# A change to a kernel

A Trainium2 kernel in Tile. Each change is traced through the code before it is run; then its result is given, and at the end why.

## The kernel

This version passes the check below. Parts that the changes do not touch are left out, as marked.

~~~python
from bisect import insort
from contextlib import ExitStack
from itertools import chain
import concourse.bass as bass
import concourse.tile as tile
from concourse import mybir
from concourse.bass import ds, ts
from concourse.masks import make_identity
from concourse._compat import with_exitstack
F32 = mybir.dt.float32
AF = mybir.ActivationFunctionType
ALU = mybir.AluOpType
AX = mybir.AxisListType
PSUM = bass.MemoryType.PSUM
P = 128
B, L, C = 16, 256, 256
NH, DH = 16, 16
WIN, SHIFT = 128, 64
HID = 1024
TOPK = 16
NCC = C // P
NT = L // P
NHC = HID // P
QSCALE = 0.25
EPS0, EPS1 = 1e-6, 1e-5
TAKEN = -(2.0 ** 126)
NW = 32
SWITCH, ISSUE = 0.1, 0.1
OWN = {"PE": 0.0, "DVE": 0.13, "ACT": 0.1, "POOL": 0.05, "SP": 0.0}
LAG = {"PE": 0.22, "DVE": 0.14, "ACT": 0.18, "POOL": 0.1, "SP": 0.2}
# ... lines 31 to 55 stand in the diff
                    continue
                same = [k for k in {*buf.writers, *buf.readers} if key is None or k is None or k == key]
                for k in same:
                    if k in buf.writers:
                        o.after.add(buf.writers[k])
                    if how == "w":
                        o.after.update(buf.readers.get(k, ()))
        for how, items in (("r", r), ("w", w)):
            for item in items:
                buf, key = item if isinstance(item, tuple) else (item, None)
                if how == "r":
                    buf.readers.setdefault(key, []).append(o)
                else:
                    if key is None:
                        buf.writers, buf.readers = {}, {}
                    buf.writers[key] = o
                    buf.readers[key] = []
        o.after.discard(o)
        for p in o.after:
            p.before.append(o)
        o.waits = len(o.after)
        self.ops.append(o)
        return o
    def order(self):
# ... lines 80 to 88 left out
        free = {e: 0.0 for e in ("PE", "DVE", "ACT", "POOL", "SP")}
        mode = None
        slots = {k: [(0.0, n) for n in range(len(v))] for k, v in self.tiles.items()}
        ready = {e: [] for e in free}
        for o in self.ops:
            if not o.waits:
                insort(ready[o.eng], (o.due, o.n, 0.0, o))
        done, open_users = [], {}
        while len(done) < len(self.ops):
            best = None
            for e, queue in ready.items():
# ... lines 100 to 124 left out
                first = min(f[0] for f in found)
                pick = min((f for f in found if f[0] <= first + NEAR), key=lambda f: f[1:3])
                if best is None or pick[0] < best[0]:
                    best = pick
            if best is None:
                raise RuntimeError(f"stuck after {len(done)} of {len(self.ops)} pieces: "
                                   f"{ {e: [(q[1], [b.kind for b in q[3].uses if b.slot is None]) for q in v[:5]] for e, v in ready.items()} }")
            start, _, n, at, o = best
# ... lines 133 to 139 stand in the diff
            for b in o.takes:
                b.slot = slots[b.kind].pop(0)[1]
                given[b.kind] += 1
                open_users[b] = len(b.users)
            for b in o.uses:
                open_users[b] -= 1
                if not open_users[b]:
                    insort(slots[b.kind], (max(u.end for u in b.users), b.slot))
# ... lines 148 to 154 stand in the diff
        return done
    def run(self):
        for o in self.order():
            for b in o.takes:
                b.t = self.tiles[b.kind][b.slot]
            o.emit()
@with_exitstack
def pixart_two_blocks(ctx: ExitStack, tc: tile.TileContext, i: dict, out: bass.AP):
# ... lines 163 to 309 stand in the diff
        "x": (5, [P, NT, C]), "cx": (3, [P, NT, C]), "st": (4, [P, NT, 6]), "mv": (4, [P, NT, 2]), "xn": (2, [P, NT, C]),
        "xT": (3, [P, NCC, L]), "q": (2, [P, NCC, L]), "q2": (2, [P, NCC, 2, L]),
        "k2": (4, [P, NCC, 2, L]), "v": (4, [P, NT, NH, NW]), "gate": (3, [P, 2, C]), "nm": (4, [P, P]), "nmT": (2, [P, L]),
        "top": (8, [P, 2, TOPK]), "ntop": (8, [P, 2]), "rest": (5, [P, 2, L]), "prT": (5, [P, 2, L]),
        "pTT": (5, [P, 4, P]), "pTO": (5, [P, 4, P]), "tr": (3, [P, 16, NW]), "rec": (3, [P, 16]), "on": (3, [P, 16, DH]),
        "oT": (2, [P, NCC, L]), "gated": (1, [P, NT, C]), "ma": (3, [P, L]), "mb": (3, [P, L]), "h": (12, [P, L]),
    }
    tiles = {k: [sb.tile(s, F32, name=f"{k}{n}") for n in range(c)] for k, (c, s) in shapes.items()}
    for kind, count in (("W", 8),):
        tiles[kind] = [ps.tile([P, 512], F32, name=f"{kind}{n}") for n in range(count)]
# ... lines 320 to 323 left out
    plan = Plan(tiles)
    op = plan.op
    def rolled(ap, b):
        return ((ap[b, SHIFT:SHIFT + P], slice(0, P), 0), (ap[b, SHIFT + P:L], slice(0, L - P - SHIFT), 1),
                (ap[b, 0:SHIFT], slice(P - SHIFT, P), 1))
    def heads_of(ap):
        return ap.rearrange("p (h d) -> p h d", d=DH)
    def load_x(b):
        x = Buf("x")
# ... lines 333 to 364 stand in the diff
            nc.gpsimd.tensor_tensor(m, m, neg_half, ALU.pow)
        op("POOL", 1.02, scales, r=[mv], w=[mv])
        for t in range(NT):
            op("POOL", 0.53, lambda t=t: nc.gpsimd.tensor_scalar(
                xn.t[:, t, :], x.t[:, t, :], mv.t[:, t, 0:1], mv.t[:, t, 1:2], ALU.subtract, ALU.mult),
               r=[x, mv], w=[(xn, t)])
        return xn
    def turned(x, also):
        w = Buf("W")
        def emit():
# ... lines 375 to 410 stand in the diff
        w = product(xT, wt, n0, [y])
        for m in range(NCC):
# ... lines 413 to 420 stand in the diff
    def values(xT, wt, n0):
        v, w = Buf("v"), Buf("W")
# ... lines 423 to 431 stand in the diff
    def probs_turned(pr, scale):
        w, pT = Buf("W"), Buf("pTT")
        def emit():
# ... lines 435 to 447 stand in the diff
            on.t[:, ds(first, n // NW), :], tr.t[:, :n // NW, 0:DH], rec.t[:, :n // NW].unsqueeze(2).to_broadcast([P, n // NW, DH]), ALU.mult),
           r=[tr, rec], w=[(on, first)])
    def turned_back(on, oT, m, q0, nq):
        op("DVE", 0.07 + nq * 0.00117, lambda: nc.vector.transpose(
            oT.t[:, m, ds(q0, nq)], on.t[:, :2 * nq // NW].rearrange("p (a q) d -> p q a d", a=2)), r=[on], w=[(oT, (m, q0))])
    def projected(oT, wt):
        pp = Buf("W")
# ... lines 455 to 462 stand in the diff
        def all_of_them():
            for piece in pieces:
                for j, s in zip(groups, banks):
                    emit(slice(32 * j, 32 * j + 32), s.t, *piece)
        made = op("PE", cost, all_of_them, r=r, w=banks, also=also, mode=32, after=after)
        return banks, made
    def weighted(pTs, v, m, pieces, cost):
        po = Buf("W")
        def emit():
            for a, kt, part, q0, nq, first, last in pieces:
                for j, pT in enumerate(pTs):
                    nc.tensor.matmul(po.t[ds(NW * j, NW), ds(q0, nq)], v.t[:, kt, 8 * m + 2 * j + a, :],
                                     pT.t.rearrange("p n q -> p (n q)")[:, ds(part, nq)], start=first, stop=last)
        op("PE", cost, emit, r=[*pTs, v], w=[po], mode=33)
        return po
    def maxima(banks, nm, groups, cols):
        for j, s in enumerate(banks):
            op("DVE", 0.61, lambda j=j, s=s: nc.vector.tensor_reduce(
                nm.t[:, ds(j, groups, step=4)], s.t.rearrange("p (g k) -> p g k", g=groups), AX.X, ALU.max, negate=True),
               r=[s], w=[(nm, j)])
    def lower(nms, q2, chunks):
        w, nmT = Buf("W"), Buf("nmT")
        rows = 8 * len(chunks)
        def emit():
            for t, nm in enumerate(nms):
                nc.tensor.transpose(w.t[:, ts(t, P)], nm.t, ident)
        op("PE", 0.28, emit, r=nms, w=[w], also=[nmT], mode=128)
        op("ACT", 0.32, lambda: nc.scalar.copy(nmT.t[:rows, :], w.t[:rows, :L]), r=[w], w=[nmT])
        def send():
# ... lines 492 to 504 stand in the diff
        v = values(xT, w_qkv, 2 * C)
        oT = Buf("oT")
        nms = [Buf("nm") for t in range(NT)]
        for t in range(NT):
# ... lines 509 to 515 stand in the diff
            on, pTs = Buf("on"), [Buf("pTO") for j in range(4)]
# ... lines 517 to 534 stand in the diff
        oT = Buf("oT")
        for m in range(NCC):
            for t in range(NT):
                pTs = []
                for jj in range(4 // TG):
                    due = b + (2 * m + t) / 4 + jj / (16 / TG)
                    plan.due = due - TG / 32
# ... lines 542 to 548 stand in the diff
                        plan.due = due + n / 32
                        found.append(topk_begun(s, top))
                    for n, f in enumerate(found):
# ... lines 552 to 575 stand in the diff
        op("ACT", 0.72, exps, r=[s, ntop], w=[pr])
        return top, rest, pr
    def topk_ended(top, rest, pr):
# ... lines 579 to 631 stand in the diff
            nms = [Buf("nm") for t in range(NT)]
# ... lines 633 to 639 stand in the diff
            on = Buf("on")
            for a in range(2):
# ... lines 642 to 650 stand in the diff
        op("DVE", 0.62, lambda: nc.vector.tensor_tensor(
            x.t.rearrange("p t c -> p (t c)"), x.t.rearrange("p t c -> p (t c)"), pp.t, ALU.add), r=[x, pp], w=[x])
# ... lines 653 to 659 stand in the diff
        total, gone = sum(o.cost for o in pieces), 0.0
# ... lines 661 to 675 stand in the diff
            topk_attention(xs[b], *ready.pop(b), b)
        first = len(plan.ops)
        if b + 1 < B:
            before(b + 1)
        stage(first, b + AHEAD[0], b + AHEAD[1])
        first = len(plan.ops)
        if b:
            plan.tag = ("mlp", b - 1)
# ... lines 684 to 694 left out
_OUTS = [((B, L, C), 'float32')]
def kernel(**inputs):
# ... lines 697 to 707 left out
    shape, dtype = _OUTS[0]
# ... lines 709 to 713 left out
~~~

## The check

Each version is built for the chip and then run in the instruction-level simulator with its race detector on. The run must end, and the outputs must be finite and agree with the reference within bounds. A version can fail by a data race, a semaphore race, a deadlock, NaN or inf, wrong values, a read of memory that it has not written, or a refusal by the build. The simulator fills memory that was never written with NaN and refuses most reads of bytes that still belong to an earlier tile. Tile gives a tile its slot at its first write; tiles of one tag take their slots in the order in which the code first writes them, while other ready work may be reordered; a deadlock over slots is found when the kernel is built.

## Change 1, to the kernel above

~~~diff
--- before.py
+++ after.py
@@ -31,25 +31,30 @@
 LOOK, NEAR, MODE_DUE = 100, 0.22, 0.1
 TG, KEEP = 4, 0.1
 AHEAD, AFTER = (-0.2, 0.61), (0.08, 1.33)
+LN_ACT = ()
+TH1 = 0
+GATE_ACT = ()
+ADD_ACT = 0
 LOOSE = ("W",)
 class Buf:
-    def __init__(self, kind):
-        self.kind, self.t, self.slot, self.rank = kind, None, None, None
+    def __init__(self, kind, t=None):
+        self.kind, self.t, self.slot, self.rank = kind, t, None, None
         self.writers, self.readers, self.users = {}, {}, []
 class Op:
-    __slots__ = ("tag", "eng", "cost", "emit", "due", "mode", "takes", "uses", "after", "before", "waits", "start", "end", "n")
+    __slots__ = ("tag", "eng", "cost", "hold", "own", "emit", "due", "mode", "takes", "uses", "after", "before", "waits", "start", "end", "n")
 class Plan:
     def __init__(self, tiles):
         self.tiles, self.ops, self.due, self.tag = tiles, [], 0.0, None
-    def op(self, eng, cost, emit, r=(), w=(), also=(), mode=None, after=()):
+    def op(self, eng, cost, emit, r=(), w=(), also=(), mode=None, after=(), hold=None, own=None):
         o = Op()
+        o.hold, o.own = cost if hold is None else hold, OWN[eng] if own is None else own
         o.eng, o.cost, o.emit, o.mode, o.n = eng, cost, emit, mode, len(self.ops)
         o.due, o.tag = self.due, self.tag
         o.after, o.before, o.takes, o.uses = {*after}, [], [], []
         for how, items in (("r", r), ("w", w), ("a", also)):
             for item in items:
                 buf, key = item if isinstance(item, tuple) else (item, None)
-                if o not in buf.users:
+                if buf.kind is not None and o not in buf.users:
                     buf.users.append(o)
                     o.uses.append(buf)
                 if how == "a":
@@ -133,7 +138,7 @@
             o.start = start
             ready[o.eng].remove((o.due, o.n, at, o))
             o.end = start + o.cost + LAG[o.eng]
-            free[o.eng] = start + (ISSUE if o.eng == "SP" else o.cost)
+            free[o.eng] = start + o.hold
             if o.eng == "PE":
                 mode = o.mode
             o.takes = [b for b in o.uses if b.slot is None]
@@ -148,7 +153,7 @@
             for s in o.before:
                 s.waits -= 1
                 if not s.waits:
-                    at = max(p.end - (LAG[p.eng] - OWN[p.eng] if p.eng == s.eng else 0.0) for p in s.after)
+                    at = max(p.end - (LAG[p.eng] - p.own if p.eng == s.eng else 0.0) for p in s.after)
                     insort(ready[s.eng], (s.due, s.n, at, s))
             done.append(o)
         self.span = max(free.values())
@@ -163,147 +168,21 @@
     nc = tc.nc
     const = ctx.enter_context(tc.tile_pool(name="const", bufs=1))
     dram = ctx.enter_context(tc.tile_pool(name="dram", bufs=1, space=bass.MemoryType.DRAM))
-    early = ExitStack()
-    ps_t = early.enter_context(tc.tile_pool(name="ps_t", bufs=2, space=PSUM))
-    ps_g = early.enter_context(tc.tile_pool(name="ps_g", bufs=2, space=PSUM))
+    def fixed(name, shape):
+        return Buf(None, const.tile(shape, F32, name=name))
     ident = const.tile([P, P], F32, name="ident")
     make_identity(nc, ident)
-    even = const.tile([P, 1], F32, name="even")
-    odd = const.tile([P, 1], F32, name="odd")
     neg_half = const.tile([P, NT], F32, name="neg_half")
     nc.gpsimd.memset(neg_half, -0.5)
+    masks = const.tile([P, 2], F32, name="masks")
+    qmasks = const.tile([P, 2], F32, name="qmasks")
+    ones = const.tile([P, 2], F32, name="ones")
     by_head = ident.rearrange("p (g two d) -> p g two d", two=2, d=DH)
-    nc.vector.tensor_reduce(even, by_head[:, :, 0, :], AX.XY, ALU.add)
-    nc.vector.tensor_reduce(odd, by_head[:, :, 1, :], AX.XY, ALU.add)
-    col_of, rows = {}, 0
-    with tc.tile_pool(name="bias_rows", bufs=1) as brp:
-        names = ["L0_xcond_b_ada", "L0_xcond_b_qkv", "L0_xcond_b_q", "L0_xcond_b_kv", "L0_xcond_b_m1",
-                 "L1_xcond_bq", "L1_xcond_bkv", "L1_xcond_bss_q", "L1_xcond_bss_kv"]
-        total = sum(i[n].shape[0] // P for n in names)
-        brows = brp.tile([total, P], F32, name="brows")
-        for n in names:
-            k = i[n].shape[0] // P
-            nc.sync.dma_start(brows[rows:rows + k, :], i[n].rearrange("(r p) -> r p", p=P))
-            col_of[n] = rows
-            rows += k
-        pb = ps_t.tile([P, 512], F32, tag="t", name="pb")
-        nc.tensor.transpose(pb[:, :total], brows, ident[:total, :total])
-        bcol = const.tile([P, total], F32, name="bcol")
-        nc.vector.tensor_copy(bcol, pb[:, :total])
-    def col(name, chunk):
-        c = col_of[name] + chunk
-        return bcol[:, c:c + 1]
-    masks = const.tile([P, 2], F32, name="masks")
-    nc.vector.tensor_copy(masks[:, 0:1], even)
-    nc.vector.tensor_copy(masks[:, 1:2], odd)
-    qmasks = const.tile([P, 2], F32, name="qmasks")
-    nc.vector.tensor_scalar(qmasks, masks, QSCALE, None, ALU.mult)
-    ones = const.tile([P, 2], F32, name="ones")
     by_pair = ident.rearrange("p (g c) -> p g c", c=2 * DH)
     for par in range(2):
+        nc.vector.tensor_reduce(masks[:, par:par + 1], by_head[:, :, par, :], AX.XY, ALU.add)
         nc.vector.tensor_reduce(ones[:, par:par + 1], by_pair[:, :, DH * (1 - par):DH * (1 - par) + 1], AX.XY, ALU.add)
-    qbias, kbias = {}, {}
-    for kind, qn, kn, k0 in (("self", "L0_xcond_b_qkv", "L0_xcond_b_qkv", 2), ("topk", "L0_xcond_b_q", "L0_xcond_b_kv", 0),
-                             ("last", "L1_xcond_bq", "L1_xcond_bkv", 0)):
-        qb = const.tile([P, 2, NCC], F32, name=f"qb_{kind}")
-        kb = const.tile([P, 2, NCC], F32, name=f"kb_{kind}")
-        for par in range(2):
-            nc.vector.tensor_scalar(qb[:, par, :], bcol[:, ds(col_of[qn], NCC)],
-                                    QSCALE if kind == "topk" else qmasks[:, par:par + 1], None, ALU.mult)
-            nc.vector.tensor_scalar(kb[:, par, :], bcol[:, ds(col_of[kn] + k0, NCC)], masks[:, par:par + 1],
-                                    0.0 if kind == "topk" else ones[:, par:par + 1], ALU.mult, ALU.add)
-        qbias[kind], kbias[kind] = qb, kb
-    half = const.tile([P, 2 * NHC], F32, name="half")
-    nc.vector.tensor_scalar(half, bcol[:, ds(col_of["L0_xcond_b_m1"], 2 * NHC)], 0.5, None, ALU.mult)
-    def weight(name, eng):
-        w = i[name]
-        k, n = w.shape
-        t = const.tile([P, k // P, n], F32, name=f"w_{name}")
-        eng.dma_start(t, w.rearrange("(c p) n -> p c n", p=P))
-        return t
-    last_row = const.tile([P, C], F32, name="last_row")
-    ada_shift = const.tile([P, 3, NCC, B], F32, name="ada_shift")
-    ada_scale = const.tile([P, 3, NCC, B], F32, name="ada_scale")
-    ss_scale = {s: const.tile([P, NCC, B], F32, name=f"ss_scale_{s}") for s in ("q", "kv")}
-    ss_bias = {s: const.tile([P, NCC, B], F32, name=f"ss_bias_{s}") for s in ("q", "kv")}
-    gates_dram = dram.tile([B, 3, 2, C], F32, name="gates_dram")
-    with tc.tile_pool(name="cond", bufs=1) as cp:
-        cond = cp.tile([B, C], F32, name="cond")
-        nc.scalar.dma_start(cond, i["cond_1024"])
-        w_ada = cp.tile([P, NCC, 9 * C], F32, name="w_ada")
-        for c in range(NCC):
-            (nc.sync, nc.scalar)[c].dma_start(w_ada[:, c, :], i["L0_xcond_w_ada"][c * P:(c + 1) * P, :])
-        w_qkv = weight("L0_xcond_w_qkv", nc.sync)
-        w_so = weight("L0_xcond_w_so", nc.sync)
-        w_co = weight("L0_xcond_w_co", nc.sync)
-        w1_p = weight("L1_xcond_Wp", nc.sync)
-        w_ss = {}
-        for s, n in (("q", "L1_xcond_Wss_q"), ("kv", "L1_xcond_Wss_kv")):
-            w_ss[s] = cp.tile([P, NCC, 2 * C], F32, name=f"w_ss_{s}")
-            nc.gpsimd.dma_start(w_ss[s], i[n].rearrange("(c p) n -> p c n", p=P))
-        nc.gpsimd.dma_start(last_row, i["L1_xcond_bp"].partition_broadcast(P))
-        b_gate = cp.tile([B, 3, C], F32, name="b_gate")
-        b_proj = cp.tile([B, 3, C], F32, name="b_proj")
-        for g, n in enumerate(("L0_xcond_b_so", "L0_xcond_b_co", "L0_xcond_b_m2")):
-            off = (3 * g + 2) * C
-            nc.gpsimd.dma_start(b_gate[:, g, :], i["L0_xcond_b_ada"][off:off + C].partition_broadcast(B))
-            nc.gpsimd.dma_start(b_proj[:, g, :], i[n].partition_broadcast(B))
-        scond = cp.tile([B, C], F32, name="scond")
-        nc.scalar.activation(scond, cond, AF.Tanh, scale=0.5)
-        nc.vector.scalar_tensor_tensor(scond, scond, 1.0, cond, ALU.add, ALU.mult)
-        nc.vector.tensor_scalar(scond, scond, 0.5, None, ALU.mult)
-        pc = ps_t.tile([P, 512], F32, tag="t", name="pc")
-        for c in range(NCC):
-            nc.tensor.transpose(pc[:, ts(c, B)], scond[:, ts(c, P)], ident[:B, :B])
-        condT = cp.tile([P, NCC, B], F32, name="condT")
-        nc.vector.tensor_copy(condT.rearrange("p c b -> p (c b)"), pc[:, :NCC * B])
-        def columns(dst, w, first, bias0, plus_one):
-            pm = ps_g.tile([P, 512], F32, tag="g", name="pm")
-            for m in range(NCC):
-                for c in range(NCC):
-                    nc.tensor.matmul(pm[:, ts(m, B)], w[:, c, ds((first + m) * P, P)], condT[:, c, :],
-                                     start=c == 0, stop=c == NCC - 1)
-            for m in range(NCC):
-                b = bcol[:, bias0 + first + m:bias0 + first + m + 1]
-                if plus_one:
-                    nc.vector.tensor_scalar(dst[:, m, :], pm[:, ts(m, B)], b, 1.0, ALU.add, ALU.add)
-                else:
-                    nc.vector.tensor_scalar(dst[:, m, :], pm[:, ts(m, B)], b, None, ALU.add)
-        for g in range(3):
-            columns(ada_shift[:, g], w_ada, 6 * g, col_of["L0_xcond_b_ada"], False)
-            columns(ada_scale[:, g], w_ada, 6 * g + 2, col_of["L0_xcond_b_ada"], True)
-        for s in ("q", "kv"):
-            columns(ss_scale[s], w_ss[s], 0, col_of[f"L1_xcond_bss_{s}"], True)
-            columns(ss_bias[s], w_ss[s], 2, col_of[f"L1_xcond_bss_{s}"], False)
-        value_bias = {}
-        for kind, n, k0, w in (("self", "L0_xcond_b_qkv", 4, w_so), ("topk", "L0_xcond_b_kv", 2, w_co),
-                               ("last", "L1_xcond_bkv", 2, w1_p)):
-            bv = cp.tile([P, NCC, P], F32, name=f"bv_{kind}")
-            nc.vector.tensor_copy(bv, bcol[:, ds(col_of[n] + k0, NCC)].unsqueeze(2).to_broadcast([P, NCC, P]))
-            pv = ps_g.tile([P, 512], F32, tag="g", name="pv")
-            for c in range(NCC):
-                nc.tensor.matmul(pv[:, :C], bv[:, c, :], w[:, c, :], start=c == 0, stop=c == NCC - 1)
-            if kind == "last":
-                nc.vector.tensor_tensor(last_row, pv[:, :C], last_row, ALU.add)
-            else:
-                g = ("self", "topk").index(kind)
-                nc.vector.tensor_tensor(b_proj[:, g, :], pv[:B, :C], b_proj[:, g, :], ALU.add)
-        grow = cp.tile([B, 3, 2, C], F32, name="grow")
-        for g in range(3):
-            pg = ps_g.tile([P, 512], F32, tag="g", name="pg")
-            for c in range(NCC):
-                nc.tensor.matmul(pg[:B, :C], condT[:, c, :], w_ada[:, c, ds((3 * g + 2) * C, C)],
-                                 start=c == 0, stop=c == NCC - 1)
-            nc.vector.tensor_tensor(grow[:, g, 0, :], pg[:B, :C], b_gate[:, g, :], ALU.add)
-            nc.vector.tensor_tensor(grow[:, g, 1, :], grow[:, g, 0, :], b_proj[:, g, :], ALU.mult)
-        nc.sync.dma_start(gates_dram, grow)
-    w_kv = weight("L0_xcond_w_kv", nc.sync)
-    w_q = weight("L0_xcond_w_q", nc.sync)
-    w_m1 = weight("L0_xcond_w_m1", nc.sync)
-    w_m2 = weight("L0_xcond_w_m2", nc.sync)
-    w1_q = weight("L1_xcond_Wq", nc.sync)
-    w1_kv = weight("L1_xcond_Wkv", nc.sync)
-    early.close()
+    nc.vector.tensor_scalar(qmasks, masks, QSCALE, None, ALU.mult)
     sb = ctx.enter_context(tc.tile_pool(name="sb", bufs=1))
     ps = ctx.enter_context(tc.tile_pool(name="ps", bufs=1, space=PSUM))
     shapes = {
@@ -333,32 +212,44 @@
         def emit():
             for src, parts, t in rolled(i["x"], b):
                 nc.sync.dma_start(x.t[parts, t, :], src)
-        op("SP", 3.0, emit, w=[x])
+        op("SP", 3.0, emit, w=[x], hold=1.5)
         return x
     def load_cx(b):
         cx = Buf("cx")
-        op("SP", 3.0, lambda: nc.sync.dma_start(cx.t, i["ctx_1024"][b].rearrange("(t p) c -> p t c", p=P)), w=[cx])
+        op("SP", 3.0, lambda: nc.sync.dma_start(cx.t, i["ctx_1024"][b].rearrange("(t p) c -> p t c", p=P)), w=[cx], hold=0.7)
         return cx
     def gate(x, b, g):
         row = Buf("gate")
-        op("SP", 3.0, lambda: nc.sync.dma_start(row.t, gates_dram[b, g].partition_broadcast(P)), w=[row])
+        op("SP", 3.0, lambda: nc.sync.dma_start(row.t, gates[g].t[b].partition_broadcast(P)),
+           r=[gates[g]], w=[row], hold=0.5)
         op("POOL", 1.3, lambda: nc.gpsimd.tensor_tensor(
             x.t, x.t, row.t[:, 1, :].unsqueeze(1).to_broadcast([P, NT, C]), ALU.add), r=[x, row], w=[x])
         return row
-    def add_gated(x, pp, row):
+    def add_gated(x, pp, row, name):
         gated = Buf("gated")
-        op("DVE", 0.62, lambda: nc.vector.tensor_tensor(
+        if name in GATE_ACT:
+            op("ACT", 0.48, lambda: nc.scalar.copy(gated.t.rearrange("p t c -> p (t c)"), pp.t), r=[pp], w=[gated])
+            op("POOL", 1.25, lambda: nc.gpsimd.tensor_tensor(gated.t, gated.t, row.t[:, 0, :].unsqueeze(1).to_broadcast([P, NT, C]), ALU.mult), r=[gated, row], w=[gated])
+        else:
+          op("DVE", 0.62, lambda: nc.vector.tensor_tensor(
             gated.t, pp.t.rearrange("p (t c) -> p t c", t=NT), row.t[:, 0, :].unsqueeze(1).to_broadcast([P, NT, C]),
             ALU.mult), r=[pp, row], w=[gated])
         op("POOL", 1.25, lambda: nc.gpsimd.tensor_tensor(x.t, x.t, gated.t, ALU.add), r=[x, gated], w=[x])
-    def normalized(x, eps):
+    def normalized(x, eps, name):
         st, mv, xn = Buf("st"), Buf("mv"), Buf("xn")
         def stats():
             for t in range(NT):
                 nc.vector.bn_stats(st.t[:, t, :], x.t[:, t, :])
             for t in range(NT):
                 nc.vector.bn_aggr(mv.t[:, t, 0:2], st.t[:, t, :])
-        op("DVE", 0.9, stats, r=[x], w=[st, mv])
+        if name in LN_ACT:
+            for t in range(NT):
+                op("ACT", 0.5, lambda t=t: nc.scalar.activation(xn.t[:, t, :], x.t[:, t, :], AF.Identity, accum_out=mv.t[:, t, 0:1]), r=[x], w=[(mv, t), (xn, t)])
+            op("POOL", 0.35, lambda: nc.gpsimd.tensor_scalar(mv.t[:, :, 0], mv.t[:, :, 0], -1 / C, None, ALU.mult), r=[mv], w=[mv])
+            for t in range(NT):
+                op("ACT", 0.6, lambda t=t: nc.scalar.activation(xn.t[:, t, :], x.t[:, t, :], AF.Square, bias=mv.t[:, t, 0:1], accum_out=mv.t[:, t, 1:2]), r=[x, (mv, t)], w=[(mv, t), (xn, t)])
+        else:
+            op("DVE", 0.9, stats, r=[x], w=[st, mv])
         def scales():
             m = mv.t[:, :, 1]
             nc.gpsimd.tensor_scalar(m, m, eps, None, ALU.add)
@@ -375,36 +266,36 @@
             for c in range(NCC):
                 for t in range(NT):
                     nc.tensor.transpose(w.t[:, ds(c * L + t * P, P)], x.t[:, t, ts(c, P)], ident)
-        op("PE", 0.5, emit, r=[x], w=[w], also=also, mode=128)
+        op("PE", 0.47, emit, r=[x], w=[w], also=also, mode=128)
         return w
-    def channel_major(x, scale=None, bias=None, b=0):
+    def channel_major(x, g=None, b=0):
         xT = Buf("xT")
         w = turned(x, [xT])
-        if scale is None:
+        if g is None:
             op("ACT", 0.5, lambda: nc.scalar.copy(xT.t.rearrange("p c l -> p (c l)"), w.t), r=[w], w=[xT])
             return xT
         def emit():
             for c in range(NCC):
                 nc.scalar.activation(xT.t[:, c, :], w.t[:, ts(c, L)], AF.Identity,
-                                     bias=bias[:, c, b:b + 1], scale=scale[:, c, b:b + 1])
-        op("ACT", 0.92, emit, r=[w], w=[xT])
+                                     bias=ada["shift", g].t[:, c, b:b + 1], scale=ada["scale", g].t[:, c, b:b + 1])
+        op("ACT", 0.92, emit, r=[w, ada["shift", g], ada["scale", g]], w=[xT])
         return xT
     def product(xT, wt, n0, also):
         w = Buf("W")
         def emit():
             for m in range(2):
                 for c in range(NCC):
-                    nc.tensor.matmul(w.t[:, ts(m, L)], wt[:, c, ds(n0 + m * P, P)], xT.t[:, c, :],
+                    nc.tensor.matmul(w.t[:, ts(m, L)], wt.t[:, c, ds(n0 + m * P, P)], xT.t[:, c, :],
                                      start=c == 0, stop=c == NCC - 1)
-        op("PE", 1.73, emit, r=[xT], w=[w], also=also, mode=128)
+        op("PE", 1.73, emit, r=[xT, wt], w=[w], also=also, mode=128)
         return w
     def queries(xT, wt, kind):
         q = Buf("q")
         w = product(xT, wt, 0, [q])
         def emit():
             for m in range(NCC):
-                nc.scalar.activation(q.t[:, m, :], w.t[:, ts(m, L)], AF.Identity, bias=qbias[kind][:, 0, m:m + 1], scale=QSCALE)
-        op("ACT", 0.73, emit, r=[w], w=[q])
+                nc.scalar.activation(q.t[:, m, :], w.t[:, ts(m, L)], AF.Identity, bias=qbias[kind].t[:, 0, m:m + 1], scale=QSCALE)
+        op("ACT", 0.73, emit, r=[w, qbias[kind]], w=[q])
         return q
     def by_parity(xT, wt, n0, kind, buf, scale, bias):
         y = Buf(buf)
@@ -413,8 +304,8 @@
             def emit(m=m):
                 for par in range(2):
                     nc.scalar.activation(y.t[:, m, par, :], w.t[:, ts(m, L)], AF.Identity,
-                                         bias=bias[kind][:, par, m:m + 1], scale=scale[:, par:par + 1])
-            op("ACT", 0.9, emit, r=[w], w=[(y, m)])
+                                         bias=bias[kind].t[:, par, m:m + 1], scale=scale[:, par:par + 1])
+            op("ACT", 0.9, emit, r=[w, bias[kind]], w=[(y, m)])
         return y
     def keys(xT, wt, n0, kind):
         return by_parity(xT, wt, n0, kind, "k2", masks, kbias)
@@ -423,9 +314,9 @@
         def emit():
             for t in range(NT):
                 for c in range(NCC):
-                    nc.tensor.matmul(w.t[:, ts(t, C)], xT.t[:, c, ts(t, P)], wt[:, c, ds(n0, C)],
+                    nc.tensor.matmul(w.t[:, ts(t, C)], xT.t[:, c, ts(t, P)], wt.t[:, c, ds(n0, C)],
                                      start=c == 0, stop=c == NCC - 1)
-        op("PE", 1.73, emit, r=[xT], w=[w], also=[v], mode=128)
+        op("PE", 1.73, emit, r=[xT, wt], w=[w], also=[v], mode=128)
         op("ACT", 0.5, lambda: nc.scalar.copy(v.t[:, :, :, 0:DH], w.t.rearrange("p (t h d) -> p t h d", t=NT, d=DH)),
            r=[w], w=[v])
         return v
@@ -435,13 +326,13 @@
             flat = pr.t.rearrange("p a k -> p (a k)")
             for n in range(4):
                 nc.tensor.transpose(w.t[:, ts(n, P)], flat[:, ts(n, P)], ident)
-        op("PE", 0.5, emit, r=[pr], w=[w], also=[pT], mode=128)
+        op("PE", 0.47, emit, r=[pr], w=[w], also=[pT], mode=128)
         flat = lambda: pT.t.rearrange("p n q -> p (n q)")
         op("ACT", 0.5, lambda: nc.scalar.activation(flat(), w.t, AF.Copy, scale=scale), r=[w], w=[pT])
         return pT
     def divided(po, on, first, n):
         tr, rec = Buf("tr"), Buf("rec")
-        op("DVE", 0.07 + n * 0.00133, lambda: nc.vector.transpose(
+        op("DVE", 0.13 + n * 0.0012, lambda: nc.vector.transpose(
             tr.t[:, :n // NW].rearrange("p q d -> p (q d)"), po.t[:, :n]), r=[po], w=[tr])
         op("DVE", 0.16, lambda: nc.vector.reciprocal(rec.t[:, :n // NW], tr.t[:, :n // NW, DH]), r=[tr], w=[rec])
         op("POOL", 0.06 + n * 0.0013, lambda: nc.gpsimd.tensor_tensor(
@@ -455,8 +346,8 @@
         def emit():
             for t in range(NT):
                 for c in range(NCC):
-                    nc.tensor.matmul(pp.t[:, ts(t, C)], oT.t[:, c, ts(t, P)], wt[:, c, :], start=c == 0, stop=c == NCC - 1)
-        op("PE", 1.73, emit, r=[oT], w=[pp], mode=128)
+                    nc.tensor.matmul(pp.t[:, ts(t, C)], oT.t[:, c, ts(t, P)], wt.t[:, c, :], start=c == 0, stop=c == NCC - 1)
+        op("PE", 1.73, emit, r=[oT, wt], w=[pp], mode=128)
         return pp
     def four(pieces, emit, cost, r, also=(), after=(), groups=range(4)):
         banks = [Buf("W") for j in groups]
@@ -492,13 +383,129 @@
             for n, m in enumerate(chunks):
                 for a in range(2):
                     nc.sync.dma_start(q2.t[DH * (1 - a)::NW, m, a, :], nmT.t[ds(8 * n + 4 * a, 4), :])
-        op("SP", 2.2, send, r=[nmT], w=[(q2, m) for m in chunks])
+        op("SP", 2.2, send, r=[nmT], w=[(q2, m) for m in chunks], hold=0.4 * len(chunks) * 2)
     def exponentials(banks, pTs):
         for s, pT in zip(banks, pTs):
             op("ACT", 0.5, lambda s=s, pT=pT: nc.scalar.activation(pT.t.rearrange("p n q -> p (n q)"), s.t, AF.Exp),
                r=[s], w=[pT])
+    bias_names = ["L0_xcond_b_qkv", "L0_xcond_b_ada", "L0_xcond_b_q", "L0_xcond_b_kv", "L0_xcond_b_m1",
+                  "L1_xcond_bq", "L1_xcond_bkv", "L1_xcond_bss_q", "L1_xcond_bss_kv"]
+    col_of, total = {}, 0
+    for n in bias_names:
+        col_of[n] = total
+        total += i[n].shape[0] // P
+    bcol = fixed("bcol", [P, total])
+    half = fixed("half", [P, 2 * NHC])
+    qbias = {k: fixed(f"qb_{k}", [P, 2, NCC]) for k in ("self", "topk", "last")}
+    kbias = {k: fixed(f"kb_{k}", [P, 2, NCC]) for k in ("self", "topk", "last")}
+    weights = {n: fixed(f"w_{n}", [P, i[n].shape[0] // P, i[n].shape[1]]) for n in (
+        "L0_xcond_w_qkv", "L0_xcond_w_so", "L0_xcond_w_q", "L0_xcond_w_kv", "L0_xcond_w_co", "L0_xcond_w_m1", "L0_xcond_w_m2",
+        "L1_xcond_Wq", "L1_xcond_Wkv", "L1_xcond_Wp")}
+    w_qkv, w_so, w_q, w_kv, w_co, w_m1, w_m2, w1_q, w1_kv, w1_p = weights.values()
+    ada = {(how, g): fixed(f"ada_{how}_{g}", [P, NCC, B]) for how in ("shift", "scale") for g in (0, 1, 2, "q", "kv")}
+    condT = fixed("condT", [P, NCC, B])
+    last_row = fixed("last_row", [P, C])
+    gates = [Buf(None, dram.tile([B, 2, C], F32, name=f"gates_{g}")) for g in range(3)]
+    def col(name, chunk):
+        c = col_of[name] + chunk
+        return bcol.t[:, c:c + 1]
+    def load_weight(n):
+        buf, k = weights[n], i[n].shape[0] * i[n].shape[1] / 256
+        op("SP", 2.0 + 0.0026 * k, lambda: nc.sync.dma_start(buf.t, i[n].rearrange("(c p) n -> p c n", p=P)), w=[buf],
+           hold=max(0.5, 0.0026 * k))
+    def biases_loaded():
+        rows = Buf("h")
+        def emit():
+            for n in bias_names:
+                k = i[n].shape[0] // P
+                nc.sync.dma_start(rows.t[col_of[n]:col_of[n] + k, :P], i[n].rearrange("(r p) -> r p", p=P))
+        op("SP", 4.7, emit, w=[rows], hold=2.7)
+        return rows
+    def biases(rows):
+        w = Buf("W")
+        op("PE", 0.2, lambda: nc.tensor.transpose(w.t[:, :total], rows.t[:total, :P], ident[:total, :total]), r=[rows], w=[w], mode=128)
+        op("DVE", 0.2, lambda: nc.vector.tensor_copy(bcol.t, w.t[:, :total]), r=[w], w=[bcol])
+    def attention_biases(kind, qn, kn, k0):
+        def emit():
+            for par in range(2):
+                nc.vector.tensor_scalar(qbias[kind].t[:, par, :], bcol.t[:, ds(col_of[qn], NCC)],
+                                        QSCALE if kind == "topk" else qmasks[:, par:par + 1], None, ALU.mult)
+                nc.vector.tensor_scalar(kbias[kind].t[:, par, :], bcol.t[:, ds(col_of[kn] + k0, NCC)], masks[:, par:par + 1],
+                                        0.0 if kind == "topk" else ones[:, par:par + 1], ALU.mult, ALU.add)
+        op("DVE", 0.65, emit, r=[bcol], w=[qbias[kind], kbias[kind]])
+    def conditioned():
+        y, sy, w = Buf("h"), Buf("h"), Buf("W")
+        op("SP", 2.0, lambda: nc.sync.dma_start(y.t[:B, :], i["cond_1024"]), w=[y], hold=0.4)
+        op("ACT", 1.7, lambda: nc.scalar.activation(sy.t[:B, :], y.t[:B, :], AF.Tanh, scale=0.5), r=[y], w=[sy])
+        def silu():
+            nc.vector.scalar_tensor_tensor(sy.t[:B, :], sy.t[:B, :], 1.0, y.t[:B, :], ALU.add, ALU.mult)
+            nc.vector.tensor_scalar(sy.t[:B, :], sy.t[:B, :], 0.5, None, ALU.mult)
+        op("DVE", 0.8, silu, r=[y, sy], w=[sy])
+        def emit():
+            for c in range(NCC):
+                nc.tensor.transpose(w.t[:, ts(c, B)], sy.t[:B, ts(c, P)], ident[:B, :B])
+        op("PE", 0.3, emit, r=[sy], w=[w], mode=128)
+        op("DVE", 0.2, lambda: nc.vector.tensor_copy(condT.t.rearrange("p c b -> p (c b)"), w.t[:, :NCC * B]), r=[w], w=[condT])
+    def ada_piece(src):
+        w = Buf("rest")
+        op("SP", 2.7, lambda: nc.sync.dma_start(w.t, src.rearrange("(c p) n -> p c n", p=P)), w=[w], hold=0.7)
+        return w
+    def ada_columns(dst, src, bias, chunk, plus_one):
+        w, pm = ada_piece(src), Buf("W")
+        def emit():
+            for m in range(NCC):
+                for c in range(NCC):
+                    nc.tensor.matmul(pm.t[:, ts(m, B)], w.t[:, c, ts(m, P)], condT.t[:, c, :], start=c == 0, stop=c == NCC - 1)
+        op("PE", 1.7, emit, r=[w, condT], w=[pm], mode=128)
+        def out_of_it():
+            for m in range(NCC):
+                if plus_one:
+                    nc.vector.tensor_scalar(dst.t[:, m, :], pm.t[:, ts(m, B)], col(bias, chunk + m), 1.0, ALU.add, ALU.add)
+                else:
+                    nc.vector.tensor_scalar(dst.t[:, m, :], pm.t[:, ts(m, B)], col(bias, chunk + m), None, ALU.add)
+        op("DVE", 0.32, out_of_it, r=[pm, bcol], w=[dst])
+    def value_bias(n, k0, w):
+        bv, pv = Buf("h"), Buf("W")
+        rep = lambda: bv.t.rearrange("p (c q) -> p c q", c=NCC)
+        op("DVE", 0.35, lambda: nc.vector.tensor_copy(
+            rep(), bcol.t[:, ds(col_of[n] + k0, NCC)].unsqueeze(2).to_broadcast([P, NCC, P])), r=[bcol], w=[bv])
+        def emit():
+            for c in range(NCC):
+                nc.tensor.matmul(pv.t[:, :C], rep()[:, c, :], w.t[:, c, :], start=c == 0, stop=c == NCC - 1)
+        op("PE", 0.86, emit, r=[bv, w], w=[pv], mode=128)
+        return pv
+    def gate_rows(g, proj, value=None):
+        rows = Buf("gate")
+        off = (3 * g + 2) * C
+        def emit():
+            nc.sync.dma_start(rows.t[:B, 0, :], i["L0_xcond_b_ada"][off:off + C].partition_broadcast(B))
+            nc.sync.dma_start(rows.t[:B, 1, :], i[proj].partition_broadcast(B))
+        op("SP", 3.0, emit, w=[rows], hold=1.0)
+        w, pg = ada_piece(i["L0_xcond_w_ada"][:, off:off + C]), Buf("W")
+        if value:
+            pv = value_bias(*value)
+            op("DVE", 0.34, lambda: nc.vector.tensor_tensor(rows.t[:B, 1, :], pv.t[:B, :C], rows.t[:B, 1, :], ALU.add), r=[pv, rows], w=[rows])
+        def product():
+            for c in range(NCC):
+                nc.tensor.matmul(pg.t[:B, :C], condT.t[:, c, :], w.t[:, c, :], start=c == 0, stop=c == NCC - 1)
+        op("PE", 0.86, product, r=[w, condT], w=[pg], mode=128)
+        def both():
+            nc.vector.tensor_tensor(rows.t[:B, 0, :], pg.t[:B, :C], rows.t[:B, 0, :], ALU.add)
+            nc.vector.tensor_tensor(rows.t[:B, 1, :], rows.t[:B, 0, :], rows.t[:B, 1, :], ALU.mult)
+        op("DVE", 0.75, both, r=[pg, rows], w=[rows])
+        op("SP", 2.5, lambda: nc.sync.dma_start(gates[g].t, rows.t[:B]), r=[rows], w=[gates[g]], hold=0.5)
+    def ada_of(g):
+        for how, n in (("shift", 3 * g), ("scale", 3 * g + 1)):
+            ada_columns(ada[how, g], i["L0_xcond_w_ada"][:, n * C:(n + 1) * C], "L0_xcond_b_ada", n * NCC, how == "scale")
+    def ss_of(s):
+        for how, n in (("scale", 0), ("shift", 1)):
+            ada_columns(ada[how, s], i[f"L1_xcond_Wss_{s}"][:, n * C:(n + 1) * C], f"L1_xcond_bss_{s}", n * NCC, how == "scale")
+    def last_bias():
+        op("SP", 2.5, lambda: nc.sync.dma_start(last_row.t, i["L1_xcond_bp"].partition_broadcast(P)), w=[last_row], hold=0.5)
+        pv = value_bias("L1_xcond_bkv", 2, w1_p)
+        op("DVE", 0.34, lambda: nc.vector.tensor_tensor(last_row.t, pv.t[:, :C], last_row.t, ALU.add), r=[pv, last_row], w=[last_row])
     def self_attention(x, b):
-        xT = channel_major(normalized(x, EPS0), ada_scale[:, 0], ada_shift[:, 0], b)
+        xT = channel_major(normalized(x, EPS0, "self"), 0, b)
         row = gate(x, b, 0)
         q2 = by_parity(xT, w_qkv, 0, "self", "q2", qmasks, qbias)
         k2 = keys(xT, w_qkv, C, "self")
@@ -509,7 +516,7 @@
             banks, _ = four([(2 * m + a, m, a) for m in range(NCC) for a in range(2)],
                             lambda rows, s, n, m, a, t=t: nc.tensor.matmul(
                                 s[:, ts(n, P)], q2.t[rows, m, a, ts(t, P)], k2.t[rows, m, a, ts(t, P)], start=True, stop=True),
-                            0.95, [q2, k2], [nms[t]])
+                            0.88, [q2, k2], [nms[t]])
             maxima(banks, nms[t], 4, 4)
         lower(nms, q2, range(NCC))
         for m in range(NCC):
@@ -517,18 +524,18 @@
             banks, _ = four([(2 * a + t, a, t) for a in range(2) for t in range(NT)],
                             lambda rows, s, n, a, t, m=m: nc.tensor.matmul(
                                 s[:, ts(n, P)], k2.t[rows, m, a, ts(t, P)], q2.t[rows, m, a, ts(t, P)], start=True, stop=True),
-                            0.95, [(q2, m), (k2, m)], pTs)
+                            0.88, [(q2, m), (k2, m)], pTs)
             exponentials(banks, pTs)
             po = weighted(pTs, v, m, [(a, t, (2 * a + t) * P, (2 * a + t) * P, P, True, True)
-                                      for a in range(2) for t in range(NT)], 0.5)
+                                      for a in range(2) for t in range(NT)], 0.88)
             divided(po, on, 0, 512)
             turned_back(on, oT, m, 0, L)
-        add_gated(x, projected(oT, w_so), row)
+        add_gated(x, projected(oT, w_so), row, "self")
     def topk_prepared(x, cx, b):
         cT = channel_major(cx)
         k2 = keys(cT, w_kv, 0, "topk")
         v = values(cT, w_kv, C)
-        xT = channel_major(normalized(x, EPS0), ada_scale[:, 1], ada_shift[:, 1], b)
+        xT = channel_major(normalized(x, EPS0, "topk"), 1, b)
         row = gate(x, b, 1)
         return queries(xT, w_q, "topk"), k2, v, row
     def topk_attention(x, q, k2, v, row, b):
@@ -542,7 +549,7 @@
                     tops = [Buf("top") for j in range(TG)]
                     banks, made = four([()], lambda rows, s, t=t, m=m: nc.tensor.matmul(
                         s, q.t[rows, m, ts(t, P)], k2.t[rows, m, :, :], start=True, stop=True),
-                        1.06, [q, k2], tops, [last_of["topk"]] if "topk" in last_of else [], range(TG * jj, TG * jj + TG))
+                        0.88, [q, k2], tops, [last_of["topk"]] if "topk" in last_of else [], range(TG * jj, TG * jj + TG))
                     last_of["topk"] = made
                     found = []
                     for n, (s, top) in enumerate(zip(banks, tops)):
@@ -552,24 +559,24 @@
                         plan.due = due + (n + TG) / 32
                         pTs.append(topk_ended(*f))
                 po = weighted(pTs, v, m, [(a, kt, (2 * a + kt) * P, a * P, P, kt == 0, kt == NT - 1)
-                                          for a in range(2) for kt in range(NT)], 0.5)
+                                          for a in range(2) for kt in range(NT)], 0.88)
                 on = Buf("on")
                 divided(po, on, 0, 256)
                 turned_back(on, oT, m, t * P, P)
-        add_gated(x, projected(oT, w_co), row)
+        add_gated(x, projected(oT, w_co), row, "topk")
     last_of = {}
     def topk_begun(s, top):
         ntop, rest, pr = Buf("ntop"), Buf("rest"), Buf("prT")
         def first():
             for a in range(2):
                 nc.vector.max(top.t[:, a, 0:8], s.t[:, ts(a, L)])
-        op("DVE", 0.68, first, r=[s], w=[(top, 0)])
+        op("DVE", 0.67, first, r=[s], w=[(top, 0)], own=0.0)
         op("POOL", 0.22, lambda: nc.gpsimd.tensor_scalar(ntop.t[:, 0:2], top.t[:, :, 0], -1.0, None, ALU.mult),
            r=[(top, 0)], w=[ntop])
         def without():
             for a in range(2):
                 nc.vector.match_replace(rest.t[:, a, :], top.t[:, a, 0:8], s.t[:, ts(a, L)], TAKEN)
-        op("DVE", 0.8, without, r=[s, (top, 0)], w=[rest])
+        op("DVE", 0.79, without, r=[s, (top, 0)], w=[rest], own=0.0)
         def exps():
             for a in range(2):
                 nc.scalar.activation(pr.t[:, a, :], s.t[:, ts(a, L)], AF.Exp, bias=ntop.t[:, a:a + 1])
@@ -579,53 +586,57 @@
         def second():
             for a in range(2):
                 nc.vector.max(top.t[:, a, 8:16], rest.t[:, a, :])
-        op("DVE", 0.68, second, r=[rest], w=[(top, 1)])
+        op("DVE", 0.67, second, r=[rest], w=[(top, 1)], own=0.0)
         def without():
             for a in range(2):
                 nc.vector.match_replace(rest.t[:, a, :], top.t[:, a, 8:16], rest.t[:, a, :], TAKEN)
-        op("DVE", 0.8, without, r=[rest, (top, 1)], w=[rest])
+        op("DVE", 0.79, without, r=[rest, (top, 1)], w=[rest])
         op("POOL", 1.25, lambda: nc.gpsimd.tensor_tensor(pr.t, rest.t, pr.t, ALU.mult), r=[rest, pr], w=[pr])
         return probs_turned(pr, 1.0 / TAKEN)
     def feed_forward(x, b):
-        xT = channel_major(normalized(x, EPS0), ada_scale[:, 2], ada_shift[:, 2], b)
+        xT = channel_major(normalized(x, EPS0, "mlp"), 2, b)
         row = gate(x, b, 2)
         def half_product(n0, also):
             w = Buf("W")
             def emit():
                 for c in range(NCC):
-                    nc.tensor.matmul(w.t[:, :L], w_m1[:, c, ds(n0, P)], xT.t[:, c, :], start=c == 0, stop=c == NCC - 1)
-            op("PE", 0.86, emit, r=[xT], w=[w], also=also, mode=128)
+                    nc.tensor.matmul(w.t[:, :L], w_m1.t[:, c, ds(n0, P)], xT.t[:, c, :], start=c == 0, stop=c == NCC - 1)
+            op("PE", 0.86, emit, r=[xT, w_m1], w=[w], also=also, mode=128)
             return w
         hs = []
         for f in range(NHC):
             ma, mb, h = Buf("ma"), Buf("mb"), Buf("h")
             pa = half_product(f * P, [h, ma])
             op("ACT", 0.36, lambda pa=pa, h=h, f=f: nc.scalar.activation(
-                h.t, pa.t[:, :L], AF.Tanh, bias=half[:, f:f + 1], scale=0.5), r=[pa], w=[h])
+                h.t, pa.t[:, :L], AF.Tanh, bias=half.t[:, f:f + 1], scale=0.5), r=[pa, half], w=[h])
             op("ACT", 0.36, lambda pa=pa, ma=ma, f=f: nc.scalar.activation(
-                ma.t, pa.t[:, :L], AF.Identity, bias=col("L0_xcond_b_m1", f)), r=[pa], w=[ma])
+                ma.t, pa.t[:, :L], AF.Identity, bias=col("L0_xcond_b_m1", f)), r=[pa, bcol], w=[ma])
             pb = half_product(HID + f * P, [mb])
             op("ACT", 0.36, lambda pb=pb, mb=mb, f=f: nc.scalar.activation(
-                mb.t, pb.t[:, :L], AF.Identity, bias=half[:, NHC + f:NHC + f + 1], scale=0.5), r=[pb], w=[mb])
+                mb.t, pb.t[:, :L], AF.Identity, bias=half.t[:, NHC + f:NHC + f + 1], scale=0.5), r=[pb, half], w=[mb])
             op("POOL", 0.7, lambda mb=mb, ma=ma: nc.gpsimd.tensor_tensor(mb.t, ma.t, mb.t, ALU.mult), r=[ma, mb], w=[mb])
-            op("DVE", 0.34, lambda mb=mb, h=h: nc.vector.scalar_tensor_tensor(
+            if TH1:
+                op("ACT", 0.3, lambda mb=mb, h=h: nc.scalar.activation(h.t, h.t, AF.Identity, bias=1.0), r=[h], w=[h])
+                op("POOL", 0.7, lambda mb=mb, h=h: nc.gpsimd.tensor_tensor(h.t, h.t, mb.t, ALU.mult), r=[h, mb], w=[h])
+            else:
+              op("DVE", 0.34, lambda mb=mb, h=h: nc.vector.scalar_tensor_tensor(
                 h.t, h.t, 1.0, mb.t, ALU.add, ALU.mult), r=[h, mb], w=[h])
             hs.append(h)
         pp = Buf("W")
         for t in range(NT):
             def emit(t=t):
                 for f in range(NHC):
-                    nc.tensor.matmul(pp.t[:, ts(t, C)], hs[f].t[:, ts(t, P)], w_m2[:, f, :], start=f == 0, stop=f == NHC - 1)
-            op("PE", 3.46, emit, r=hs, w=[(pp, t)], mode=128)
-        add_gated(x, pp, row)
+                    nc.tensor.matmul(pp.t[:, ts(t, C)], hs[f].t[:, ts(t, P)], w_m2.t[:, f, :], start=f == 0, stop=f == NHC - 1)
+            op("PE", 3.46, emit, r=[*hs, w_m2], w=[(pp, t)], mode=128)
+        add_gated(x, pp, row, "mlp")
     def last_attention(x, b):
         cx = load_cx(b)
-        cT = channel_major(normalized(cx, EPS1), ss_scale["kv"], ss_bias["kv"], b)
+        cT = channel_major(normalized(cx, EPS1, "lastc"), "kv", b)
         k2 = keys(cT, w1_kv, 0, "last")
         v = values(cT, w1_kv, C)
-        xT = channel_major(normalized(x, EPS1), ss_scale["q"], ss_bias["q"], b)
+        xT = channel_major(normalized(x, EPS1, "last"), "q", b)
         op("POOL", 1.3, lambda: nc.gpsimd.tensor_tensor(
-            x.t, x.t, last_row.unsqueeze(1).to_broadcast([P, NT, C]), ALU.add), r=[x], w=[x])
+            x.t, x.t, last_row.t.unsqueeze(1).to_broadcast([P, NT, C]), ALU.add), r=[x, last_row], w=[x])
         q2 = by_parity(xT, w1_q, 0, "last", "q2", qmasks, qbias)
         oT = Buf("oT")
         for m in range(NCC):
@@ -633,7 +644,7 @@
             for t in range(NT):
                 banks, _ = four([(a,) for a in range(2)], lambda rows, s, a, t=t, m=m: nc.tensor.matmul(
                     s[:, ts(a, L)], q2.t[rows, m, a, ts(t, P)], k2.t[rows, m, a, :], start=True, stop=True),
-                    1.0, [(q2, m), (k2, m)], [nms[t]])
+                    0.88, [(q2, m), (k2, m)], [nms[t]])
                 maxima(banks, nms[t], 2, 4)
             lower(nms, q2, [m])
         for m in range(NCC):
@@ -642,9 +653,9 @@
                 pTs = [Buf("pTO") for j in range(4)]
                 banks, _ = four([(kt,) for kt in range(NT)], lambda rows, s, kt, a=a, m=m: nc.tensor.matmul(
                     s[:, ts(kt, L)], k2.t[rows, m, a, ts(kt, P)], q2.t[rows, m, a, :], start=True, stop=True),
-                    0.95, [(q2, m), (k2, m)], pTs)
+                    0.88, [(q2, m), (k2, m)], pTs)
                 exponentials(banks, pTs)
-                po = weighted(pTs, v, m, [(a, kt, kt * L, 0, L, kt == 0, kt == NT - 1) for kt in range(NT)], 0.9)
+                po = weighted(pTs, v, m, [(a, kt, kt * L, 0, L, kt == 0, kt == NT - 1) for kt in range(NT)], 0.88)
                 divided(po, on, 8 * a, 256)
             turned_back(on, oT, m, 0, L)
         pp = projected(oT, w1_p)
@@ -653,7 +664,7 @@
         def emit():
             for dst, parts, t in rolled(out, b):
                 nc.sync.dma_start(dst, x.t[parts, t, :])
-        op("SP", 2.5, emit, r=[x])
+        op("SP", 2.5, emit, r=[x], hold=1.5)
     xs, ready = {}, {}
     def stage(first, due0, due1):
         pieces = plan.ops[first:]
@@ -661,15 +672,43 @@
         for o in pieces:
             o.due = due0 + (due1 - due0) * gone / total
             gone += o.cost
-    def before(b):
-        xs[b] = load_x(b)
-        cx = load_cx(b)
+    def before(b, cx=None):
+        if cx is None:
+            xs[b], cx = load_x(b), load_cx(b)
         plan.tag = ("self", b)
         self_attention(xs[b], b)
         plan.tag = ("prep", b)
         ready[b] = topk_prepared(xs[b], cx, b)
-    before(0)
+    xs[0] = load_x(0)
+    conditioned()
+    rows = biases_loaded()
+    load_weight("L0_xcond_w_qkv")
+    ada_of(0)
+    biases(rows)
+    attention_biases("self", "L0_xcond_b_qkv", "L0_xcond_b_qkv", 2)
+    cx0 = load_cx(0)
+    load_weight("L0_xcond_w_kv")
+    attention_biases("topk", "L0_xcond_b_q", "L0_xcond_b_kv", 0)
+    load_weight("L0_xcond_w_so")
+    gate_rows(0, "L0_xcond_b_so", ("L0_xcond_b_qkv", 4, w_so))
+    ada_of(1)
+    load_weight("L0_xcond_w_q")
+    load_weight("L0_xcond_w_co")
+    gate_rows(1, "L0_xcond_b_co", ("L0_xcond_b_kv", 2, w_co))
+    before(0, cx0)
     stage(0, -1.0, 0.0)
+    first = len(plan.ops)
+    ada_of(2)
+    gate_rows(2, "L0_xcond_b_m2")
+    op("DVE", 0.2, lambda: nc.vector.tensor_scalar(half.t, bcol.t[:, ds(col_of["L0_xcond_b_m1"], 2 * NHC)], 0.5, None, ALU.mult),
+       r=[bcol], w=[half])
+    for n in ("L0_xcond_w_m1", "L0_xcond_w_m2", "L1_xcond_Wkv", "L1_xcond_Wq", "L1_xcond_Wp"):
+        load_weight(n)
+    attention_biases("last", "L1_xcond_bq", "L1_xcond_bkv", 0)
+    ss_of("kv")
+    ss_of("q")
+    last_bias()
+    stage(first, -0.6, 0.3)
     for b in range(B + 1):
         if b < B:
             plan.tag = ("topk", b)
~~~

### Trace

1. The diff in order.
 - Constants: `LN_ACT`, `TH1`, `GATE_ACT` and `ADD_ACT` are all empty or zero.
 - `Buf` takes an optional tile. `Op` gains `hold` and `own`. `Plan.op` skips slot accounting when `buf.kind is None`.
 - `order`: `free` and `at` use the per-op `hold` and `own`.
 - Setup: the `early`, `bias_rows` and `cond` pools go, and with them `ps_t`, `ps_g`, `gates_dram` and the direct loads. `masks`, `qmasks` and `ones` are now built directly.
 - Helpers: weights, biases and ada columns become `Buf`s listed in `r=`. Costs are retuned.
 - New planned setup ops: `load_weight`, `biases_loaded`, `biases`, `attention_biases`, `conditioned`, `ada_columns`, `value_bias`, `gate_rows`, `last_bias`. They borrow tiles of kinds `h`, `rest`, `gate` and `W`.
 - Driver: a new sequence of setup calls comes before `before(0, cx0)`, and a second group follows it.

2. Slot accounting for fixed buffers. Could a `Buf(None, …)` enter `takes` and index `slots[None]`? Now `if buf.kind is not None and o not in buf.users` guards both `users.append` and `uses.append`, and `takes` is built from `o.uses`. The dependency loops do not test `kind`, so writers and readers of fixed buffers are still recorded. `run` sets `b.t` only for `takes`, so the fixed tile survives. This closes.

3. Switch-valued branches. `name in GATE_ACT` and `name in LN_ACT` are tests against `()`, and `TH1` is 0, so the old arms run: DVE multiply, `stats`, and the DVE `scalar_tensor_tensor`. The ACT arms emit nothing. This closes.

4. Masks. `masks[:, par:par + 1]` is reduced from `by_head[:, :, par, :]`: par 0 is the old `even`, par 1 the old `odd`. `qmasks` is computed after both. `ones` is unchanged. These are emitted before the plan runs, so every later reader follows the write.

5. Shapes of borrowed tiles.
 - Bias rows: 6 + 18 + 2 + 4 + 16 + 2 + 4 + 4 + 4 = 60 rows, if the sizes follow C = 256 and HID = 1024. `rows.t[:60, :P]` fits `h` of [128, 256], and its transpose needs 60 columns of a 512-column bank.
 - `ada_piece` loads a 256×256 source as [128, 2, 256] into `rest` [P, 2, L]: an exact fit.
 - `value_bias` views `h` as [128, 2, 128]: an exact fit.
 - `gate_rows` uses `rows.t[:B]`, which is [16, 2, 256], and DRAM `gates[g]` is [16, 2, 256]. `gates[g].t[b].partition_broadcast(P)` gives [128, 2, 256] for `row`.
 No mismatch appears.

6. PSUM groups in `ada_columns`. For m = 0, c = 0 then 1 go into columns 0–15 with start then stop; m = 1 uses columns 16–31 of the same bank. Could the second start spoil the first group? The Trainium skill (PSUM) says a first matmul clears status bits over its bank and quadrants, not data. Group 0 has already ended when group 1 starts, so its data stays. This closes. `out_of_it` reads `pm` after the PE op through `r=[pm, bcol]`.

7. Write before read for each fixed buffer, by the record order of the driver. For a read, the plan makes a dependency only on an earlier-recorded writer: `if k in buf.writers: o.after.add(buf.writers[k])`.
 - `condT`: written by `conditioned()`, before every `ada_columns`. Good.
 - `w_qkv`: loaded before `before(0, cx0)`. Good. `w_kv`, `w_so`, `w_q` and `w_co` are likewise loaded, and `w_so` precedes `gate_rows(0)`, `w_co` precedes `gate_rows(1)`.
 - `gates[0]` and `gates[1]`: written before `before(0, cx0)`. `gates[2]`, `half`, `ada[…, 2]`, `w_m1` and `w_m2` come in the second group, before the loop that calls the feed forward.
 - `bcol`: the question is whether the write is recorded before its first reader. The driver prints
 `rows = biases_loaded()`, `load_weight("L0_xcond_w_qkv")`, `ada_of(0)`, `biases(rows)`, `attention_biases("self", …)`.
 The write is `op("DVE", 0.2, lambda: nc.vector.tensor_copy(bcol.t, w.t[:, :total]), r=[w], w=[bcol])`, inside `biases`. The reader inside `ada_of(0)` is `op("DVE", 0.32, out_of_it, r=[pm, bcol], w=[dst])`, with `col(bias, chunk + m)` giving `bcol.t[:, c:c + 1]`. The reader is recorded first.

8. That order by hand. `ada_of(0)` makes two calls.
 - First call, shift, n = 0: `out_of_it` meets `bcol` with `writers = {}` and `readers = {}`. `same` is empty for `bcol`, so `after` gets only the matmul op that wrote `pm`. Then `bcol.readers = {None: [o]}`.
 - Second call, scale, n = 1: `readers = {None: [o]}`, but the read adds only writers, and there are none. `readers` becomes two ops.
 - `biases(rows)`: the copy has `how == "w"`, `same = [None]`, and `o.after.update(buf.readers.get(k, ()))` adds both readers.
 The bias copy therefore waits, in the plan, for both `out_of_it` ops.

9. Could the priority order rescue it? `Plan.op` sets `o.waits = len(o.after)` and `order` inserts an op into `ready` only when its waits reach zero, so the copy cannot be picked before the readers on any choice of due times. `stage(0, -1.0, 0.0)` alters only `due`. `run` emits in that order, so Tile sees the `tensor_scalar` reading `bcol` columns 6 and 7 (shift), then `6 + 2` and `6 + 3` (scale), before any write to `bcol`.

10. Could another write fill `bcol` earlier? `bcol = fixed("bcol", [P, total])` only creates the tile. No memset and no DMA names it; `biases_loaded` writes the `h` tile `rows`, not `bcol`. Tile orders by traced program order, so it keeps the later copy behind the read and does not reverse it. Tile gives the tile its slot at its first write, which has not come at those four instructions. The read is of bytes never written.

11. Remaining places, briefly. `attention_biases`, later `ada_of(1)`, `gate_rows`, `half` and `last_bias` read `bcol` after `biases` is recorded, so they gain the dependency. `last_row` is loaded, then added to, with `r=[pv, last_row]`. The bank count is 8 for `W`, and the two removed PSUM pools had been closed earlier.

12. Weighing. The shape, PSUM and slot questions close. One fault is certain on every schedule: the first ada shift and scale add bias columns from `bcol` before the copy that fills it, and the plan's own anti-dependency fixes that order. The forecast is a read of never-written memory. NaN spreading through `ada["shift", 0]` and `ada["scale", 0]` would be the consequence if the read itself were let through, so it ranks second.

Verdict before the run: it reads memory that it has not written, or goes out of bounds (chance of passing: 3 in 100).

### Result

The version read memory that it had not written, or went out of bounds.

~~~text
RuntimeError: Attempt to read data for sbuf tensor bcol_205 (id: 119) accessed memory that's uninitialized
~~~

## Trying a fix

Steps 7 and 8 found this fault. The message's `bcol_205` is the tile `bcol`: both `out_of_it` pieces of `ada_of(0)` are recorded ahead of the copy in `biases(rows)`. Recording that writer first supplies the missing dependency; the other printed readers already follow it.

~~~diff
--- before.py
+++ after.py
@@ -684,6 +684,6 @@
     rows = biases_loaded()
     load_weight("L0_xcond_w_qkv")
+    biases(rows)
     ada_of(0)
-    biases(rows)
     attention_biases("self", "L0_xcond_b_qkv", "L0_xcond_b_qkv", 2)
     cx0 = load_cx(0)
~~~

With the copy recorded first, `r=[pm, bcol]` makes every ada column piece wait for it in any plan order, and the copy itself needs only `rows` and one `W` bank. No tile or slot count changes. The remaining risk is a second fault hidden by the early stop, such as slot pressure on the borrowed `h`, `rest`, `gate` or `W` tiles; the shapes and write orders traced elsewhere fit, so a pass is likely. Chance of passing: 88 in 100.

The patched version passed the check.

The run confirms that the swapped order passes the simulator's check and that the hidden second fault the forecast allowed for did not show; the patched version was not run on a chip. The patch cures the fault: both `out_of_it` pieces now wait for the copy that fills `bcol`. It adds no order beyond that true dependency and keeps the planned setup whole. The printed code shows no other place to mend.

## Why change 1 failed

The deciding rule comes from the code: `Plan.op` makes a reader wait only for a writer already recorded (`if k in buf.writers: o.after.add(buf.writers[k])`), and due times cannot undo that. Before the change, direct setup code copied into `bcol` ahead of the first call of `columns`. A chip would be harmed too: by the emitted order the four scalar columns are read before anything fills them, so the first shift and scale would take whatever the SBUF held (not run).

The trace in hindsight. The forecast was right. Steps 7 to 10 decided it, and they hold. Recounted, the 60 rows hold if the sizes are as step 5 assumes, and columns 6, 7, 8 and 9 follow from `col_of["L0_xcond_b_ada"]` = 6 with chunks 0 and 2. Step 5 rests on bias lengths that are not printed, and says so. The refusal came at the read itself, so the spread of NaN that step 12 ranked second was not seen. The trace's answers to the shape, PSUM and slot questions are supported by the pass of the patched version, in the simulator only.

To carry over. When setup code moves into a planner that links a read only to writes already recorded, check for every shared buffer that its write is recorded before its first read; here a later write becomes a successor of the read.
